# A change to a kernel

A Trainium2 kernel in raw Bass. Each change is traced through the code before it is run; then its result is given, and at the end why.

## The reference

~~~python
import numpy as np
import jax
import jax.numpy as jnp
def _softmax(x, axis=-1):
    return jax.nn.softmax(x, axis=axis)
def _gelu(x):
    return jax.nn.gelu(x, approximate=True)
def _silu(x):
    return jax.nn.silu(x)
def _sigmoid(x):
    return jax.nn.sigmoid(x)
def _layernorm(x, axis=-1, eps=1e-05):
    m = jnp.mean(x, axis=axis, keepdims=True)
    v = jnp.var(x, axis=axis, keepdims=True)
    return (x - m) / jnp.sqrt(v + eps)
def _scatter_add(tgt, idx, src, axis=0):
    return tgt.at[idx].add(src)
def _segment_sum(src, seg, n):
    return jax.ops.segment_sum(src, seg, n)
kernel_name = 'mk_gnn_preln_d1_gnn_r8_358d78'
def setup_inputs(seed: int=0):
    np.random.seed(seed)
    _w = jnp.asarray
    def _rec_inputs():
        import jax
        import jax.numpy as jnp
        _gk = jax.random.key(seed)
        x = -4.129e-05 + 1 * jax.random.normal(jax.random.fold_in(_gk, 1), (6250, 128), jnp.float32)
        src = jax.random.randint(jax.random.fold_in(_gk, 2), (200000,), 0, 6250, jnp.int32)
        dst = jax.random.randint(jax.random.fold_in(_gk, 3), (200000,), 0, 6250, jnp.int32)
        _o = jnp.argsort(dst, stable=True)
        src = src[_o]
        dst = dst[_o]
        edge_type_16 = jax.random.randint(jax.random.fold_in(_gk, 12), (200000,), 0, 16, jnp.int32)
        return (x, src, dst, edge_type_16)
    x, src, dst, edge_type_16 = _rec_inputs()
    def _L0_gnn_setup():
        import jax, jax.numpy as jnp
        import numpy as np
        N_NODES = 6250
        N_REL = 16
        EMB = 128
        N_BASES = 16
        N_EDGES = 125000
        key = jax.random.key(seed)
        ks = jax.random.split(key, 9)
        src = jax.random.randint(ks[0], (N_EDGES,), 0, N_NODES)
        rel = jax.random.randint(ks[1], (N_EDGES,), 0, N_REL)
        dst = jax.random.randint(ks[2], (N_EDGES,), 0, N_NODES)
        embeddings = jax.random.normal(ks[3], (N_NODES, EMB), dtype=jnp.float32)
        tokeys = jax.random.normal(ks[4], (EMB, EMB), dtype=jnp.float32) / np.sqrt(EMB)
        toqueries = jax.random.normal(ks[5], (EMB, EMB), dtype=jnp.float32) / np.sqrt(EMB)
        relations = jax.random.normal(ks[6], (N_REL, EMB), dtype=jnp.float32)
        comps = jax.random.normal(ks[7], (N_REL, N_BASES), dtype=jnp.float32) / np.sqrt(N_BASES)
        bases_w = jax.random.normal(ks[8], (N_BASES, EMB, EMB), dtype=jnp.float32) / np.sqrt(EMB)
        return {'src': src, 'rel': rel, 'dst': dst, 'embeddings': embeddings, 'tokeys': tokeys, 'toqueries': toqueries, 'relations': relations, 'comps': comps, 'bases_w': bases_w}
    _L0_gnn_all = _L0_gnn_setup()
    _L0_gnn_in = {k: v for k, v in _L0_gnn_all.items() if k in ('tokeys', 'toqueries', 'relations', 'comps', 'bases_w')}
    del _L0_gnn_all
    return {'x': x, 'src': src, 'dst': dst, 'edge_type_16': edge_type_16, 'L0_gnn_tokeys': _L0_gnn_in['tokeys'], 'L0_gnn_toqueries': _L0_gnn_in['toqueries'], 'L0_gnn_relations': _L0_gnn_in['relations'], 'L0_gnn_comps': _L0_gnn_in['comps'], 'L0_gnn_bases_w': _L0_gnn_in['bases_w']}
def reference(x, src, dst, edge_type_16, L0_gnn_tokeys, L0_gnn_toqueries, L0_gnn_relations, L0_gnn_comps, L0_gnn_bases_w):
    import jax
    import jax.numpy as jnp
    def _L0_gnn_ref(src, rel, dst, embeddings, tokeys, toqueries, relations, comps, bases_w):
        import jax, jax.numpy as jnp
        import numpy as np
        N_NODES = 6250
        N_REL = 16
        EMB = 128
        N_BASES = 16
        N_EDGES = 125000
        n, e = embeddings.shape
        r = relations.shape[0]
        si, pi, oi = (src, rel, src)
        semb = embeddings[si] @ tokeys.T
        oemb = embeddings[oi] @ toqueries.T
        pemb = relations[pi]
        dots = jnp.sum(semb * pemb * oemb, axis=1) / e
        values = jnp.exp(dots)
        fr = src + n * rel
        to = dst
        rowsum = jax.ops.segment_sum(values, fr, num_segments=r * n)
        values = values / rowsum[fr]
        msgs = values[:, None] * embeddings[to]
        output = jax.ops.segment_sum(msgs, fr, num_segments=r * n)
        output = output.reshape(r, n, e)
        weights = jnp.einsum('rb,bij->rij', comps, bases_w)
        out = jnp.einsum('rij,rnj->ni', weights, output)
        return jax.nn.relu(out)
    h = jnp.maximum(_layernorm(x, axis=-1), 0.0)
    x = x + _L0_gnn_ref(src, edge_type_16, dst, h, L0_gnn_tokeys, L0_gnn_toqueries, L0_gnn_relations, L0_gnn_comps, L0_gnn_bases_w)
    return x
_drawn_inputs = setup_inputs
def setup_inputs(seed=0):
    import zlib
    import numpy as np
    out = dict(_drawn_inputs(seed))
    spreads = {}
    factors = {}
    for name, (base, spread) in spreads.items():
        noise = np.random.default_rng([zlib.crc32(name.encode()), seed]).standard_normal(out[name].shape)
        drawn = base * np.exp(spread * noise) if base else spread * noise
        out[name] = jnp.asarray(drawn.astype(out[name].dtype))
    for name, factor in factors.items():
        out[name] = (out[name] * factor).astype(out[name].dtype)
    return out
~~~

## The kernel

This version passes the check below. Parts that the changes do not touch are left out, as marked.

~~~python
from contextlib import ExitStack
import concourse.bass as bass
from concourse import mybir
from concourse.alu_op_type import AluOpType as ALU
ACT = mybir.ActivationFunctionType
AX = mybir.AxisListType
F32 = mybir.dt.float32
F16 = mybir.dt.float16
BF16 = mybir.dt.bfloat16
I32 = mybir.dt.int32
P = 128
EMB = 128
EPS = 1e-5
def program(nc, x, src, dst, rel, tokeys, toqueries, relations, comps, bases_w, out):
    N = x.shape[0]
    E = src.shape[0]
    R = relations.shape[0]
    NBASE = comps.shape[1]
    assert R == 16 and NBASE == 16 and x.shape[1] == EMB
    NB = -(-N // P)
    LASTN = N - (NB - 1) * P
    EP = 125
    NCOL = E // EP
    TC = 32
    NCH = NCOL // TC
    assert E == EP * NCOL and NCOL == NCH * TC
    WIN = 80
# ... lines 28 to 41 stand in the diff
    EK = EP // 16 * 16
    Z = nc.dram_tensor("Z_messages", (ZROWS, EMB), F32, kind="Internal").ap()
    stream = nc.dram_tensor("bucket_streams", (NREC // P, P), F32, kind="Internal").ap()
    flat = stream.rearrange("(o a) p -> o (a p)", o=1)
    by_window = stream.rearrange("a p -> (a p)").rearrange("(a w) -> a w", w=WIN)
    with ExitStack() as ctx:
        def sb(name, shape, dt):
            return ctx.enter_context(nc.sbuf_tensor(name, shape, dt))
        def sem(name):
            return ctx.enter_context(nc.semaphore(name))
        bank = [ctx.enter_context(nc.psum_tensor(f"bank{i}", [P, 512], F32)) for i in range(8)]
        arena = sb("arena", [P, 3 * G * EMB], F32)
        Q = P // NBASE
        bases = arena[:, 0:EMB * EMB // Q].rearrange("p (h j) -> p h j", j=EMB)
        Gbuf = [arena[:, p * G * EMB:(p + 1) * G * EMB].rearrange("p (k i) -> p k i", k=G) for p in range(2)]
        OW = arena[:, 2 * G * EMB:3 * G * EMB].rearrange("p (k n) -> p k n", k=G)
        marks = arena[0:NB, 2 * G * EMB:3 * G * EMB]
# ... lines 59 to 61 left out
        OHS = [stage[0:EP, 4096 + p * 2048:4096 + (p + 1) * 2048].bitcast(F16)
               [:, 0:TC * WIN].rearrange("p (t s) -> p t s", s=WIN) for p in range(2)]
        OHN = [stage[:, p * G * 64:(p + 1) * G * 64].bitcast(BF16).rearrange("p (k n) -> p k n", k=G) for p in range(2)]
        HALF = NB * R // 2
# ... lines 66 to 90 left out
        identf = sb("identf", [P, P], F32)
# ... lines 92 to 96 left out
        OHB = [sb(f"OHB{p}", [EP, TC, NBP], F16) for p in range(2)]
# ... lines 98 to 108 left out
        ORT = late[:, 0:G // 2 * P].bitcast(BF16).rearrange("p (k e) -> p k e", e=P)
# ... lines 110 to 114 left out
        POS = sb("POS", [NS, NCH + 1], F32)
        POSI = sb("POSI", [NS, 1], I32)
        MX = sb("MX", [NS, 1], F32)
        ENDS = sb("ENDS", [NS, 2], F32)
# ... lines 119 to 126 left out
        QI = sb("QI", [P, 2], I32)
        qmask = sb("qmask", [P, P // NBASE], F32)
        compsB = sb("compsB", [P, R], F32)
        compsD = sb("compsD", [P, P // NBASE, R], F32)
        WT = sb("WT", [P, R, EMB], F32)
        H = sb("H", [P, EMB], F32)
        HT = [sb(f"HT{p}", [P, P], F32) for p in range(2)]
        SO = sb("SO", [P, 2 * P], F32)
# ... lines 135 to 143 stand in the diff
        RI = sb("RI", [P, G], I32)
        IDX = [sb(f"IDX{p}", [P, G], I32) for p in range(2)]
        NLI = sb("NLI", [P, 2, G], I32)
        NLF = sb("NLF", [P, G], BF16)
        INV = sb("INV", [P, G], F32)
        RRF = sb("RRF", [P, G], BF16)
        OHR = [sb(f"OHR{p}", [P, G, R], BF16) for p in range(2)]
# ... lines 151 to 159 left out
        O = [sb(f"O{p}", [P, EMB], F32) for p in range(2)]
        small = M2[0:EP, 0:4, :, :].rearrange("p k x r -> p (k x r)")
        gen_bucket, gen_bw = small[:, 0:NB], small[:, 64:64 + NB]
        gen_r, gen_we = small[:, 128:128 + R], small[:, 160:161]
        gen_node = PR[0][0:EP, :]
        gen_nodeT = HT[0][:, 0:EP]
        gen_rows = SO[0:EP, 0:EMB]
# ... lines 167 to 174 stand in the diff
        s = {n: sem("s_" + n) for n in names}
# ... lines 176 to 181 stand in the diff
        def over_t(ap, n):
            return ap.unsqueeze(2).broadcast_to([ap.shape[0], ap.shape[1], n])
        def over_b(ap, n):
            return ap.unsqueeze(1).broadcast_to([ap.shape[0], n, *ap.shape[1:]])
        def pairs(ap):
            return ap.rearrange("p (c two) -> p c two", two=2)
        def over_pairs(ap, n):
            return ap.unsqueeze(2).broadcast_to([ap.shape[0], ap.shape[1], n, 2])
        NCOUNT = bank[7][0:NS, 0:1]
        S8M = bank[0][0:EP, 0:NG * NS]
        BTM = bank[1][0:EP, 0:NG * NS]
        DM = bank[2][0:WIN, 0:2 * NS]
# ... lines 194 to 196 left out
        TPB = (5, 6, 7)
        LKB = ((0, 1), (6, 7))
# ... lines 199 to 206 left out
        def dyn(i):
            return not isinstance(i, int)
        block = ctx.enter_context(nc.Block())
        @block.sync
        def _(sp):
            ev = lambda a: a.rearrange("(p c) -> p c", p=EP)
            for k, a in enumerate((src, dst, rel)):
                sp.dma_start(raw[k][0:EK, :], ev(a)[0:EK, :]).then_inc(s["edges_in"], 16)
                sp.dma_start(raw[k][EK:EP, :], ev(a)[EK:EP, :]).then_inc(s["edges_in"], 16)
            for k in range(4):
                sp.dma_start(X[:, XB[k]:XB[k + 1], :], x[XB[k] * P:XB[k + 1] * P, :].rearrange("(b p) i -> p b i", p=P))\
                    .then_inc(x_in[k], 16)
                if k == 0:
                    sp.dma_start(bases.rearrange("p h j -> p (h j)"), bases_w.rearrange("b (q h) j -> (b q) (h j)", q=Q))\
                        .then_inc(s["bases_in"], 16)
            sp.wait_ge(s["const"], 1)
            LK = LASTN // 16 * 16
            sp.dma_start(X[0:LK, NB - 1, :], x[(NB - 1) * P:(NB - 1) * P + LK, :]).then_inc(x_in[4], 16)
# ... lines 225 to 231 stand in the diff
                    sp.wait_ge(s["z_sb"], i * 4 + k + 1)
                    sp.dma_start(zr[:, k * 512:(k + 1) * 512], ZS[par][0:n, k * 512:(k + 1) * 512]).then_inc(zst[par], 16)
            LOW = (HOLE - 1) // P // 2
            with sp.Fori(0, LOW) as j:
                store_z(j * 2, 0, 0)
                store_z(j * 2 + 1, 1, 0)
            with sp.Fori(LOW, (NB - 1) // 2) as j:
                store_z(j * 2, 0, 2)
                store_z(j * 2 + 1, 1, 2)
            store_z(NB - 1, 0, 2, LASTN)
            sp.wait_ge(s["scat"], NCH * 16)
# ... lines 243 to 273 stand in the diff
                sp.wait_ge(ost[1], 16 * (NB // 2))
            with sp.If(bad > 0):
                sp.wait_ge(zst[0], 64 * ((NB + 1) // 2))
                sp.wait_ge(zst[1], 64 * (NB // 2))
                for k, a in enumerate((src, dst, rel)):
                    sp.dma_start(raw[k], ev(a)).then_inc(s["g_edges"], 16)
                sp.wait_ge(s["g_out"], 1)
                sp.dma_start(out[0:(NB - 1) * P, :].rearrange("(b p) i -> p b i", p=P), X[:, 0:NB - 1, :])\
                    .then_inc(s["g_stored"], 16)
                sp.dma_start(out[(NB - 1) * P:N, :], X[0:LASTN, NB - 1, :]).then_inc(s["g_stored"], 16)
                sp.wait_ge(s["g_stored"], 32)
        @block.gpsimd
        def _(pool):
# ... lines 287 to 297 left out
            g.memset(before16[:], 1.0)
            g.memset(ones16[:], 1.0)
            g.memset(upto16[:], 16.0)
            g.memset(both[:], 0.0)
            g.memset(spread[:], 0.0)
# ... lines 303 to 309 stand in the diff
            for t, fill in ((identf, 1.0), (ident4k, 4096.0), (ident16, 1.0), (identb, 1.0)):
                g.affine_select(out=t[:], in_=t[:], compare_op=ALU.not_equal, fill=fill, base=0,
                                pattern=[[-1, P]], channel_multiplier=1)
            g.affine_select(out=spread[:], in_=spread[:], compare_op=ALU.not_equal, fill=1.0, base=0,
                            pattern=[[1, NBASE], [0, Q]], channel_multiplier=-1)
            g.affine_select(out=before16[:], in_=before16[:], compare_op=ALU.is_gt, fill=0.0, base=0,
                            pattern=[[1, EP]], channel_multiplier=-1)
# ... lines 317 to 322 left out
            g.affine_select(out=both[:], in_=both[:], compare_op=ALU.not_equal, fill=1.0, base=-NBP,
                            pattern=[[-1, NB]], channel_multiplier=1).then_inc(s["const"], 1)
            g.memset(marks, float(SENT)).then_inc(s["marks_sb"], 1)
            pool.wait_ge(s["wt_mm"], 4)
            for p in range(2):
                g.memset(Gbuf[p], 0.0).then_inc(s["marks_sb"], 1)
# ... lines 329 to 334 left out
            def window_index(i, par):
                if dyn(i) or i >= 2:
                    pool.wait_ge(s["scat"], i * 16 - 16)
                g.tensor_copy(IDXW[par][:], POS[:, bass.ds(i, 1)]).then_inc(s["idxw"], 1)
            def scatter(i, par):
                pool.wait_ge(s["rec_sb"], i + 1)
                pool.wait_ge(s["idxw"], i + 1)
# ... lines 342 to 348 stand in the diff
            def key_query(i, par):
                pool.wait_ge(s["so_sb"], i + 1)
                if dyn(i) or i >= 2:
                    pool.wait_ge(s["rec_mm"], i - 1)
                g.tensor_tensor(PR[par][:], SO[:, 0:P], SO[:, P:2 * P], ALU.mult).then_inc(s["prod"], 1)
# ... lines 354 to 364 left out
            pool.wait_ge(s["zrow"], 16)
            pool.wait_ge(s["nt_row"], 1)
            bad = pool.value_load(ROWI[0:1, 3 * NB:3 * NB + 1], min_val=0, max_val=16 * NB)
            with pool.If(bad < 1):
                def gather(b, par):
                    n = pool.value_load(ROWI[0:1, bass.ds(b, 1)], min_val=FLOOR, max_val=G)
# ... lines 371 to 386 stand in the diff
                gather(0, 0)
                gather(1, 1)
                with pool.Fori(1, (NB - 1) // 2) as j:
                    gather(j * 2, 0)
                    gather(j * 2 + 1, 1)
                gather(NB - 1, 0)
            with pool.If(bad > 0):
                with pool.Fori(0, NCOL) as t:
                    pool.wait_ge(s["g_idx"], t + 1)
                    pool.sem_inc(s["pool_go"], 1)
# ... lines 397 to 399 left out
        def _(dve):
            v = nc.vector
            cnt = {}
            def chain(ins, name):
                cnt[name] = cnt.get(name, 0) + 1
                ins.then_inc(s[name], 1)
                dve.wait_ge(s[name], cnt[name])
            dve.wait_ge(s["edges_in"], 96)
            SRC, DST, REL, A, B = raw
            v.tensor_scalar(A, SRC, 7, None, ALU.logical_shift_right).then_inc(s["edges_done"], 1)
# ... lines 410 to 416 left out
            v.scalar_tensor_tensor(out=B, in0=DST, scalar=BIG, in1=B, op0=ALU.mult, op1=ALU.add).then_inc(s["edges_done"], 1)
# ... lines 418 to 423 left out
            v.tensor_tensor(compsD[:], over_t(qmask[:], R), over_b(compsB[:], Q), ALU.mult).then_inc(s["comps_d"], 1)
# ... lines 425 to 463 left out
            def payload(i, par, k):
                if dyn(i) or i >= 2:
                    dve.wait_ge(s["d_mm"], i - 1)
                half = (hi2, lo2)[k]
# ... lines 468 to 483 left out
                v.tensor_tensor(M[:, :, 36:48], M[:, :, 24:36], M[:, :, 36:48], ALU.add).then_inc(s["half"], 1)
            def offsets(i):
# ... lines 486 to 488 left out
                with nc.allow_low_precision("whole numbers"):
                    v.tensor_reduce(RK16[:], M[:, :, 36:NBP], AX.X, ALU.add).then_inc(s["m_sum"], 1)
            def ranks(i):
# ... lines 492 to 494 left out
                v.tensor_tensor(RK2[:], RK16[:].unsqueeze(2).broadcast_to([EP, TC, 2]), LOC[:, bass.ds(i * TC, TC)].unsqueeze(2).broadcast_to([EP, TC, 2]),
                                ALU.add).then_inc(s["rk"], 1)
            def rank_onehot(i, par):
# ... lines 498 to 500 left out
                v.tensor_tensor(OHS[par].rearrange("p t (c two) -> p t c two", two=2), over_b(pairs(iotaS[:]), TC),
                                over_pairs(RK2[:], WIN // 2), ALU.is_equal).then_inc(s["ohs"], 1)
# ... lines 503 to 521 left out
            run_steps(dve, step, NCH)
            dve.wait_ge(s["pos"], NCH)
            v.tensor_reduce(MX[:], COUNT[:], AX.X, ALU.max).then_inc(s["mx"], 1)
            v.tensor_tensor(ENDS[:, 0:1], POS[:, NCH:NCH + 1], POS[:, 0:1], ALU.subtract).then_inc(s["ends"], 1)
            dve.wait_ge(s["mx"], 1)
            v.tensor_scalar(ENDS[:, 1:2], MX[:], float(WIN), None, ALU.is_gt).then_inc(s["ends"], 1)
# ... lines 528 to 543 stand in the diff
                def records(b):
                    dve.wait_ge(s["rl_t"], b + 1)
                    if dyn(b) or b >= 1:
                        dve.wait_ge(s["dec"], b * 2)
                        dve.wait_ge(s["idx"], b)
                    v.tensor_copy(RI[:], bank[3][:, 0:G]).then_inc(s["ri"], 1)
                def tables(b, par):
                    dve.wait_ge(s["ri"], b + 1)
                    if dyn(b) or b >= 1:
                        dve.wait_ge(s["rrf"], b)
# ... lines 554 to 567 stand in the diff
                        dve.wait_ge(s["ow"], b * 9 - 9)
                        dve.wait_ge(s["ord"], b - 1)
                    v.tensor_tensor(OHR[par][:], over_b(iotaP[:, 0:R], G), over_t(RRF[:], R), ALU.is_equal)\
                        .then_inc(s["ohr"], 1)
                    v.tensor_tensor(OHN[par], over_b(iotaP, G), over_t(NLF[:], P), ALU.is_equal)\
                        .then_inc(s["ohn"], 1)
                def gather_index(b, par):
                    dve.wait_ge(s["ri"], b + 1)
                    if dyn(b) or b >= 2:
                        dve.wait_ge(s["acc"], b - 1)
                    v.tensor_scalar(IDX[par][:], RI[:], 7, None, ALU.logical_shift_right).then_inc(s["idx"], 1)
                def own_counts(b):
                    dve.wait_ge(s["cnt"], b + 1)
                    if dyn(b) or b >= 1:
                        dve.wait_ge(s["cx"], b)
                    for h in range(2):
                        v.tensor_tensor(own8[:, 4 * h:4 * h + 4, :], bank[h][:, :].rearrange("p (t n) -> p t n", t=4),
                                        over_t(T8[:, 4 * h:4 * h + 4], P), ALU.mult).then_inc(s["cm"], 1)
                    dve.wait_ge(s["cm"], b * 2 + 2)
                    if dyn(b) or b >= 1:
                        dve.wait_ge(s["cs"], b)
                    v.tensor_copy(VR[:], V[:, bass.ds(b, 1), :].broadcast_to([P, 8, R])).then_inc(s["vr"], 1)
                    v.tensor_reduce(CX[:], own8.rearrange("p t n -> p n t"), AX.X, ALU.add).then_inc(s["cx"], 1)
                def weights(b, par):
                    dve.wait_ge(s["cs"], b + 1)
                    base = 10 * b
                    def link(ins, k):
                        ins.then_inc(s["w"], 1)
                        dve.wait_ge(s["w"], base + k)
# ... lines 597 to 609 left out
                    for h in range(2):
                        half = slice(64 * h, 64 * h + 64)
                        v.scalar_tensor_tensor(out=BD[half, h, :], in0=W3[half, 0, :], scalar=X3[half, 0:1],
                                               in1=WC[half, 1, :], op0=ALU.mult, op1=ALU.add).then_inc(s["bd"], 1)
                def weighted_onehot(b, par):
                    if dyn(b) or b >= 1:
                        dve.wait_ge(s["acc"], b)
                    for k in range(5):
                        dve.wait_ge(s["lk"], b * 5 + k + 1)
                        for h in range(2 if k < 4 else 1):
                            n = 8 * k + 4 * h
                            v.tensor_tensor(OW[:, n:n + 4, :], OHN[par][:, n:n + 4, :],
                                            bank[LKB[k % 2][h]][:, :].rearrange("p (t n) -> p t n", t=4), ALU.mult)\
                                .then_inc(s["ow"], 1)
                def finish(b, par):
                    dve.wait_ge(s["acc"], b + 1)
# ... lines 626 to 649 left out
                v.tensor_copy(iotaP, iotaN[:]).then_inc(s["iota_p"], 1)
                v.memset(BD[:], 0.0).then_inc(s["iota_p"], 1)
                identt = identf[:].rearrange("p (t r) -> p t r", r=R)
                v.tensor_reduce(CX[:, 0:R], identt.rearrange("p t r -> p r t"), AX.X, ALU.add).then_inc(s["masks"], 1)
                v.tensor_reduce(T8[:], identt, AX.X, ALU.add).then_inc(s["masks"], 1)
                dve.wait_ge(s["masks"], 2)
# ... lines 656 to 661 stand in the diff
                for b in range(2):
                    stepb(b, b, 0)
                with dve.Fori(1, (NB - 1) // 2) as j:
                    stepb(j * 2, 0, j * 16 - 16)
                    stepb(j * 2 + 1, 1, j * 16)
# ... lines 667 to 673 stand in the diff
                chain(v.tensor_scalar(raw[3], raw[1], 12, 1, ALU.logical_shift_right, ALU.logical_shift_left), "g_prep")
                chain(v.tensor_tensor(raw[4], raw[1], raw[3], ALU.add), "g_prep")
                chain(v.tensor_scalar(raw[4], raw[4], 4, None, ALU.logical_shift_left), "g_prep")
                chain(v.tensor_tensor(raw[3], raw[4], raw[2], ALU.bitwise_or), "g_prep")
                chain(v.tensor_copy(gen_rel, raw[2]), "g_prep")
                chain(v.memset(gen_cnt, 0.0), "g_prep")
                chain(v.memset(gen_acc, 0.0), "g_prep")
                dve.sem_inc(s["g_counted"], 2)
                dve.sem_inc(s["g_added"], 2)
                def masks(t, base):
# ... lines 684 to 689 left out
                    dve.wait_ge(s["g_mask"], base + 3)
                    v.tensor_tensor(gen_br, over_t(gen_bucket, R), over_b(gen_r, NB), ALU.mult).then_inc(s["g_mask"], 1)
                    dve.wait_ge(s["g_mask"], base + 4)
# ... lines 693 to 704 left out
                with dve.Fori(0, NCOL) as t:
                    v.tensor_copy(gen_idx, raw[3][:, bass.ds(t, 1)]).then_inc(s["g_idx"], 1)
# ... lines 707 to 728 left out
        def _(act):
# ... lines 730 to 833 left out
            for i in range(NB - 1, NCH + 2):
                step(i, i % 2, (i // 2) * 64)
            act.wait_ge(s["nt_row"], 1)
            bad = act.value_load(ROWI[0:1, 3 * NB:3 * NB + 1], min_val=0, max_val=16 * NB)
            with act.If(bad < 1):
                def spread_relations(b, par):
                    act.wait_ge(s["ohr"], b + 1)
# ... lines 841 to 846 stand in the diff
                        act.wait_ge(s["lk"], b * 5)
                    for k in range(3):
                        n = min(8, G // 2 - 8 * k)
                        a.copy(ORT[:, 8 * k:8 * k + n, :].rearrange("p k e -> p (k e)"),
# ... lines 851 to 856 stand in the diff
                with act.Fori(1, (NB - 1) // 2) as j:
                    bucket(j * 2, 0)
                    bucket(j * 2 + 1, 1)
                bucket(NB - 1, 0)
            with act.If(bad > 0):
                with act.Fori(0, NCOL) as t:
                    act.wait_ge(s["g_turn_mm"], t + 1)
                    a.copy(gen_nodeT, bank[6][:, 0:EP]).then_inc(s["g_turned"], 1)
        @block.tensor
        def _(pe):
            t_ = nc.tensor
# ... lines 868 to 870 left out
            t_.transpose(bank[4][:, P:2 * P], wload[:, 1, :], identf[:]).then_inc(s["kq_t"], 1)
# ... lines 872 to 879 left out
            for h in range(EMB // Q):
                mm = t_.matmul(bank[h // 4][:, (h % 4) * Q * R:(h % 4 + 1) * Q * R], bases[:, h, :],
                               compsD[:].rearrange("p q r -> p (q r)"), start=(h % 4 == 0), stop=True, skip_group_check=True)
                if h % 4 == 3:
                    mm.then_inc(s["wt_mm"], 1)
            pe.wait_ge(s["wt_sb"], 16)
            eye = ident16[0:EP, 0:EP]
            def sums(i, par):
# ... lines 888 to 890 left out
                for j in range(GW):
                    mm = t_.matmul(S8M, eye, OHB[par][:].rearrange("p (h g j) b -> p j g h b", h=2, g=NG)[:, j, :, :, :],
                                   start=(j == 0), stop=(j == GW - 1))
                mm.then_inc(s["s8"], 1)
            def prefix(i):
# ... lines 896 to 903 left out
                for k in range(1, NG):
                    mm = t_.matmul(BTM[:, k * NS:(k + 1) * NS], eye, S8[:, k - 1, :], start=False, stop=(k == NG - 1))
# ... lines 906 to 911 left out
            def compact(i, par):
# ... lines 913 to 916 left out
                for t in range(TC):
                    h = t // HC
                    mm = t_.matmul(DM[:, h * NS:(h + 1) * NS], OHS[par][:, t, :],
# ... lines 920 to 927 left out
            def messages(i, par):
                for k in range(4):
                    if dyn(i) or i >= 1 or k >= 2:
                        pe.wait_ge(s["z_sb"], i * 4 + k - 1)
                    t_.matmul(bank[4 + k % 2][:, :], HT[par][:], WT[:, 4 * k:4 * k + 4, :].rearrange("p r i -> p (r i)"),
                              start=True, stop=True).then_inc(s["z_mm"], 1)
            def records(i, par):
# ... lines 935 to 938 left out
                if dyn(i) or i < NB:
                    pe.wait_ge(s["prod"], i + 1)
# ... lines 941 to 960 left out
            sums(0, 0)
            prefix(0)
            run_steps(pe, step, NCH)
            pe.wait_ge(s["s8_sb"], NCH)
            pe.wait_ge(s["ends"], 2)
# ... lines 966 to 978 stand in the diff
            bad = pe.value_load(ROWI[0:1, 3 * NB:3 * NB + 1], min_val=0, max_val=16 * NB)
            with pe.If(bad < 1):
                def turn_records(b, par, rl_total):
                    pe.wait_ge(rl[par], rl_total)
                    if dyn(b) or b >= 1:
                        pe.wait_ge(s["ri"], b)
                    if dyn(b) or b >= 2:
                        pe.wait_ge(s["w"], b * 10 - 10)
                    pe.sem_inc(s["pe_go"], 1)
                    t_.transpose(bank[3][:, 0:G], RL[par][:], identf[0:G, 0:G]).then_inc(s["rl_t"], 1)
                def tables(b, par):
                    pe.wait_ge(s["ohn"], b + 1)
                    pe.wait_ge(s["ohr"], b + 1)
                    if dyn(b) or b >= 1:
                        pe.wait_ge(s["ow"], b * 9)
                    for k in range(9):
                        n = min(8, G - k // 2 * 8)
                        mm = t_.matmul(bank[k % 2][0:n * R, :],
# ... lines 997 to 999 left out
                    mm.then_inc(s["cnt"], 1)
                    if dyn(b) or b >= 1:
                        pe.wait_ge(s["oht"], b * 3)
                    pe.wait_ge(s["ord"], b + 1)
                    for k in range(G // 2):
                        mm = t_.transpose(bank[TPB[k // 8]][:, :].bitcast(BF16)[:, k % 8 * P:(k % 8 + 1) * P],
                                          ORD[:, 2 * k:2 * k + 2, :, :].rearrange("p k x r -> p (k x r)"), identb[:])
                    mm.then_inc(s["tp"], 1)
                def sum_counts(b):
                    pe.wait_ge(s["v"], NCH)
                    pe.wait_ge(s["cx"], b + 1)
                    if dyn(b) or b + 1 < NB:
                        pe.wait_ge(s["ri"], b + 2)
                    pe.wait_ge(s["vr"], b + 1)
                    t_.matmul(VT, VR[:].rearrange("p t r -> p (t r)"), identf[:], start=True, stop=True)
                    t_.matmul(CNT, RS[:].rearrange("p t r -> p (t r)"), CX[:], start=True, stop=True).then_inc(s["cs"], 1)
                def lookups(b):
                    pe.wait_ge(s["oht"], b * 3 + 3)
                    pe.wait_ge(s["bd"], b * 2 + 2)
                    for k in range(5):
                        if k >= 2:
                            pe.wait_ge(s["ow"], b * 9 + 2 * k - 2)
                        for m in range(4 if k < 4 else 2):
                            mm = t_.matmul(bank[LKB[k % 2][m // 2]][:, m % 2 * 2 * P:(m % 2 + 1) * 2 * P], ORT[:, 4 * k + m, :],
                                           BD[:].rearrange("p t n -> p (t n)"), start=(m % 2 == 0), stop=True,
# ... lines 1025 to 1038 stand in the diff
                        turn_records(b + 1, 1 - par, rl_total)
                    if dyn(b) or b < NB:
                        tables(b, par)
                        sum_counts(b)
                    if dyn(b) or b >= 1:
                        aggregate(b - 1, 1 - par)
# ... lines 1045 to 1054 left out
            with pe.If(bad > 0):
                with pe.Fori(0, NCOL) as t:
                    pe.wait_ge(s["g_mask"], t * 4 + 4)
                    pe.wait_ge(s["g_counted"], t * 2 + 2)
                    for k in range(2):
                        mm = t_.matmul(bank[k][:, 0:HALF], gen_node, gen_br_flat[:, k * HALF:(k + 1) * HALF],
                                       start=True, stop=True)
                    mm.then_inc(s["g_cnt_mm"], 1)
                pe.wait_ge(s["g_counted"], NCOL * 2 + 2)
                with pe.Fori(0, NCOL) as t:
                    pe.wait_ge(s["g_mask"], t * 4 + 4 * NCOL + 4)
                    t_.transpose(bank[6][:, 0:EP], gen_node, identf[0:EP, 0:EP]).then_inc(s["g_turn_mm"], 1)
                    pe.wait_ge(s["g_turned"], t + 1)
                    for k in range(2):
                        mm = t_.matmul(bank[k][0:EP, 0:HALF], gen_nodeT, gen_w[:, k * HALF:(k + 1) * HALF],
                                       start=True, stop=True)
                    mm.then_inc(s["g_lk"], 1)
# ... lines 1072 to 1094 left out
~~~

## The check

Each version is built for the chip and then run in the instruction-level simulator with its race detector on. The run must end, and the outputs must be finite and agree with the reference within bounds. A version can fail by a data race, a semaphore race, a deadlock, NaN or inf, wrong values, a read of memory that it has not written, or a refusal by the build. The simulator fills memory that was never written with NaN and refuses most reads of bytes that still belong to an earlier tile.

## Change 1, to the kernel above

~~~diff
--- before.py
+++ after.py
@@ -28,14 +28,17 @@
     G = 36
     BCAP = G * P
     STRIDE = 2 * BCAP
-    FLOOR = 32
+    FLOOR = 31
+    MOST = (G - 1) * P
     BIG = 2048.0
     NBP = NB + NB % 2
     NS = 2 * NBP
     HC = TC // 2
     GW = 8
     NG = HC // GW
-    NREC = NS * STRIDE + P * WIN
+    TOP = (NS - 1) * STRIDE
+    NREC = -(-(TOP + E + 2 * BCAP) // (8 * WIN)) * 8 * WIN
+    assert NREC % P == 0 and TOP % P == 0
     HOLE = int(2 * BIG) + 1
     SENT = HOLE << 11
     ZROWS = max(N, HOLE + 1) * R + 2 * R
@@ -135,9 +138,12 @@
         PR = [sb(f"PR{p}", [P, P], F32) for p in range(2)]
         V = sb("V", [P, NB, R], F32)
         zrow = sb("zrow", [2 * R, EMB], F32)
-        NT = sb("NT", [NB, 6], F32)
+        NT = sb("NT", [NB, 17], F32)
         NTI = sb("NTI", [NB, 2], I32)
-        ROWI = sb("ROWI", [1, 4 * NB + 1], I32)
+        ROWI = sb("ROWI", [1, 7 * NB + 1], I32)
+        PM = sb("PM", [P, G], F32)
+        LOHI = sb("LOHI", [P, 2 * NB], F32)
+        NX = sb("NX", [NB, 2, P], F32)
         upto16 = sb("upto16", [NB, NB], F32)
         PARI = sb("PARI", [NB, 2], I32)
         RL = [sb(f"RL{p}", [G, P], F32) for p in range(2)]
@@ -167,8 +173,8 @@
         gen_idx = RI[0:EP, 0:1]
         names = """const x_in0 x_in1 x_in2 x_in3 x_in4 w_in bases_in edges_in kq_t kq_sb wt_mm wt_sb comps_d edge edges_done
             dup dense loc stat varr stdd ln ohb s8 s8_sb bt bt_sb ncount own fold half m_sum rk ohs idxw mx pos pay d_mm d_sb rec_mm rec_sb scat
-            h th ht so_mm so_sb prod z_mm z_sb zst0 zst1 zrow v ends ends_mm nt nt_mm nt_row join sp_go marks_sb marks_st
-            rl0 rl1 rl_t ri dec nlf idx inv rrf ohn ohr ord vr cnt cm cx cs masks x3 w w3 bd tp oht lk ow gat0 gat1 acc o ost0 ost1
+            h th ht so_mm so_sb prod z_mm z_sb zst0 zst1 zrow v ends ends_mm nt nt_total nt_mm nt_row shared act_go join sp_go marks_sb marks_st
+            rl0 rl1 rl_t ri dec nlf idx inv rrf ohn ohr ord vr cnt cm cx cs masks x3 w w3 bd tp oht lk ow gat0 gat1 land0 land1 land2 land3 acc o ost0 ost1
             pool_go pe_go iota_p
             g_edges g_prep g_mask g_cnt_mm g_counted g_idx g_rows g_turn_mm g_turned g_lk g_own g_msg
             g_sum_mm g_added g_out g_stored""".split()
@@ -176,6 +182,11 @@
         zst = [s["zst0"], s["zst1"]]
         rl = [s["rl0"], s["rl1"]]
         gat = [s["gat0"], s["gat1"]]
+        land = [s[f"land{k}"] for k in range(4)]
+        GROUP = 8
+        PACED = FLOOR - 1
+        FIRSTK = 1
+        group_tiles = [range(max(FIRSTK, GROUP * q), min(GROUP * (q + 1), PACED)) for q in range(4)]
         ost = [s["ost0"], s["ost1"]]
         x_in = [s[f"x_in{k}"] for k in range(5)]
         XB = [(NB - 1) * k // 4 for k in range(5)]
@@ -225,7 +236,8 @@
             sp.dma_start(X[LK:LASTN, NB - 1, :], x[(NB - 1) * P + LK:N, :]).then_inc(x_in[4], 16)
             sp.dma_start(Z[(HOLE - 1) * R:(HOLE + 1) * R, :], zrow[:, :]).then_inc(s["zrow"], 16)
             sp.wait_ge(s["marks_sb"], 1)
-            sp.dma_start(stream[NBP * STRIDE // P:(NBP + NB) * STRIDE // P, :].rearrange("(b s) p -> b (s p)", s=STRIDE // P)[:, 0:G * P], marks).then_inc(s["marks_st"], 16)
+            sp.dma_start(stream[STRIDE // P:(1 + NB) * STRIDE // P, :].rearrange("(b s) p -> b (s p)", s=STRIDE // P)[:, 0:G * P], marks).then_inc(s["marks_st"], 16)
+            sp.dma_start(stream[TOP // P - 1:TOP // P, :], marks[0:1, 0:P]).then_inc(s["marks_st"], 16)
             def store_z(i, par, skip, n=P):
                 zr = Z[bass.ds(i * (P * R) + skip * R, n * R), :].rearrange("(p r) i -> p (r i)", r=R)
                 for k in range(4):
@@ -243,31 +255,45 @@
             sp.wait_ge(s["nt_row"], 1)
             bad = sp.value_load(ROWI[0:1, 3 * NB:3 * NB + 1], min_val=0, max_val=16 * NB)
             with sp.If(bad < 1):
-                def join_halves(b):
-                    end = sp.value_load(ROWI[0:1, bass.ds(b + 3 * NB + 1, 1)], min_val=0, max_val=NB * STRIDE + BCAP)
-                    sp.dma_start(flat[:, bass.ds(end, BCAP)], flat[:, bass.ds((b + NBP) * STRIDE, BCAP)]).then_inc(s["join"], 16)
-                def bucket(b, par):
+                def join(b, half):
+                    at = sp.value_load(ROWI[0:1, bass.ds(b + (3 + half) * NB + 1, 1)], min_val=0, max_val=TOP + E + P)
+                    sp.dma_start(flat[:, bass.ds(at, BCAP)], flat[:, bass.ds((NS - 1 - half * NBP - b) * STRIDE, BCAP)])\
+                        .then_inc(s["join"], 16)
+                def load_records(b, par):
+                    row = sp.value_load(ROWI[0:1, bass.ds(b + 5 * NB + 1, 1)], min_val=0, max_val=(TOP + E) // P)
+                    sp.dma_start(RL[par][:, :], stream[bass.ds(row, G), :]).then_inc(rl[par], 16)
+                def bucket(b, par, rl_total):
                     if dyn(b) or b < NB:
-                        sp.wait_ge(s["join"], b * 16 + 16)
+                        sp.wait_ge(s["join"], b * 32 + 16)
                         sp.sem_inc(s["sp_go"], 1)
-                        if dyn(b) or b + 1 < NB:
-                            join_halves(b + 1)
+                        if dyn(b) or 1 <= b < NB - 1:
+                            join(b + 1, 0)
+                            sp.wait_ge(s["join"], b * 32 + 32)
+                            sp.sem_inc(s["sp_go"], 1)
                         if dyn(b) or b >= 2:
                             sp.wait_ge(s["rl_t"], b - 1)
                             sp.sem_inc(s["sp_go"], 1)
-                        sp.dma_start(RL[par][:, :], stream[bass.ds(b * (STRIDE // P), G), :]).then_inc(rl[par], 16)
+                        load_records(b, par)
+                    if dyn(b) or b + 1 < NB:
+                        sp.wait_ge(rl[par], rl_total)
+                        sp.sem_inc(s["sp_go"], 1)
+                        if not dyn(b) and b == 0:
+                            join(1, 0)
+                            sp.wait_ge(s["join"], 32)
+                            sp.sem_inc(s["sp_go"], 1)
+                        join(b + 1, 1)
                     if dyn(b) or b >= 2:
                         store_out(b - 2, par)
                 def store_out(b, par, n=P):
                     sp.wait_ge(s["o"], b + 1)
                     sp.dma_start(out[bass.ds(b * P, n), :], O[par][0:n, :]).then_inc(ost[par], 16)
-                join_halves(0)
-                bucket(0, 0)
-                bucket(1, 1)
+                join(0, 1)
+                bucket(0, 0, 16)
+                bucket(1, 1, 16)
                 with sp.Fori(0, (NB - 1) // 2 - 1) as j:
-                    bucket(j * 2 + 2, 0)
-                    bucket(j * 2 + 3, 1)
-                bucket(NB - 1, 0)
+                    bucket(j * 2 + 2, 0, j * 16 + 32)
+                    bucket(j * 2 + 3, 1, j * 16 + 32)
+                bucket(NB - 1, 0, None)
                 store_out(NB - 2, 1)
                 store_out(NB - 1, 0, LASTN)
                 sp.wait_ge(ost[0], 16 * ((NB + 1) // 2))
@@ -303,7 +329,8 @@
             g.iota(QI[:, 0:1], [[0, 1]], base=0, channel_multiplier=1)
             g.iota(PARI[:, 0:1], [[0, 1]], base=0, channel_multiplier=1)
             g.memset(epsc[:], EPS)
-            g.iota(POSI[:], [[0, 1]], base=0, channel_multiplier=STRIDE)
+            g.iota(POSI[:], [[0, 1]], base=TOP, channel_multiplier=-STRIDE)
+            g.iota(PM[:], [[P, G]], base=-P, channel_multiplier=1, allow_small_or_imprecise_dtypes=True)
             g.drain().then_inc(s["const"], 1)
             pool.wait_ge(s["const"], 2)
             g.tensor_copy(POS[:, 0:1], POSI[:])
@@ -342,7 +369,7 @@
                 if dyn(i) or i >= 1:
                     pool.wait_ge(s["scat"], i * 16)
                 else:
-                    pool.wait_ge(s["marks_st"], 16)
+                    pool.wait_ge(s["marks_st"], 32)
                 pool.sem_inc(s["pool_go"], 1)
                 g.indirect_dma_start(by_window, bass.IndirectOffsetOnAxis(IDXW[par][:, 0:1], 1), REC[par][:], None)\
                     .then_inc(s["scat"], 16)
@@ -371,16 +398,25 @@
                     pool.wait_ge(s["idx"], b + 1)
                     if dyn(b) or b >= 2:
                         pool.wait_ge(s["acc"], b - 1)
+                        pool.wait_ge(s["shared"], b - 1)
                     pool.sem_inc(s["pool_go"], 1)
+                    def group_landed(b, q):
+                        pool.wait_ge(land[q], (b + 1) * 16 * len(group_tiles[q]))
+                        pool.sem_inc(s["pool_go"], 1)
                     def tile(k):
+                        if k < PACED and k == group_tiles[k // GROUP][0]:
+                            if k >= 2 * GROUP:
+                                group_landed(b, k // GROUP - 2)
+                            elif dyn(b) or b >= 1:
+                                group_landed(b - 1, k // GROUP + 2)
                         g.indirect_dma_start(Gbuf[par][:, k, :], None, Z, bass.IndirectOffsetOnAxis(IDX[par][:, k:k + 1], 0))\
-                            .then_inc(gat[par], 16)
+                            .then_inc(land[k // GROUP] if k < PACED else gat[par], 16)
                     def tail(k):
                         with pool.If(n > k):
                             tile(k)
                             if k + 1 < G:
                                 tail(k + 1)
-                    for k in range(FLOOR):
+                    for k in range(FIRSTK, FLOOR):
                         tile(k)
                     tail(FLOOR)
                 pool.wait_ge(s["marks_sb"], 3)
@@ -528,16 +564,42 @@
             dve.wait_ge(s["ends_mm"], 1)
             chain(v.tensor_copy(NT[:, 0:1], bank[0][0:NB, 0:1]), "nt")
             chain(v.tensor_scalar(NT[:, 4:5], bank[0][0:NB, 1:2], 1.0, None, ALU.min), "nt")
-            chain(v.tensor_scalar(NTI[:, 0:1], NT[:, 0:1], float(P - 1), None, ALU.add), "nt")
+            col = lambda k: NT[:, k:k + 1]
+            chain(v.tensor_scalar(NTI[:, 0:1], col(0), float(P - 1), None, ALU.add), "nt")
+            chain(v.tensor_scalar(NTI[:, 1:2], NTI[:, 0:1], 7, 7, ALU.logical_shift_right, ALU.logical_shift_left), "nt")
+            chain(v.tensor_tensor(col(5), NTI[:, 1:2], col(0), ALU.subtract), "nt")
+            chain(v.tensor_scalar(col(7), PARI[:, 0:1], 0.0, None, ALU.is_equal), "nt")
+            chain(v.tensor_tensor(col(5), col(5), col(7), ALU.mult), "nt")
+            chain(v.tensor_tensor(col(5), col(5), col(0), ALU.add), "nt")
+            chain(v.tensor_scalar(col(7), col(5), 1.0 / 16.0, None, ALU.mult), "nt")
+            dve.wait_ge(s["nt_total"], 1)
+            chain(v.tensor_copy(col(8), bank[0][0:NB, 2:3]), "nt")
+            chain(v.scalar_tensor_tensor(out=col(9), in0=col(7), scalar=-16.0, in1=col(8), op0=ALU.mult, op1=ALU.add), "nt")
+            chain(v.tensor_scalar(NTI[:, 0:1], col(9), float(P - 1), None, ALU.add), "nt")
             chain(v.tensor_scalar(NTI[:, 1:2], NTI[:, 0:1], 7, None, ALU.logical_shift_right), "nt")
-            chain(v.tensor_scalar(NT[:, 1:2], NTI[:, 1:2], float(FLOOR), None, ALU.max), "nt")
+            chain(v.tensor_scalar(col(15), NTI[:, 1:2], float(TOP // P - 1), None, ALU.add), "nt")
+            chain(v.tensor_scalar(col(10), NTI[:, 1:2], float(P), None, ALU.mult), "nt")
+            chain(v.tensor_tensor(col(11), col(9), col(10), ALU.subtract), "nt")
+            chain(v.tensor_tensor(col(12), col(11), col(0), ALU.add), "nt")
+            chain(v.tensor_scalar(NTI[:, 0:1], col(12), float(P - 1), None, ALU.add), "nt")
+            chain(v.tensor_scalar(NTI[:, 1:2], NTI[:, 0:1], 7, None, ALU.logical_shift_right), "nt")
+            chain(v.tensor_copy(col(16), NTI[:, 1:2]), "nt")
+            chain(v.tensor_scalar(col(1), col(16), 1.0, float(FLOOR), ALU.add, ALU.max), "nt")
             chain(v.tensor_scalar(PARI[:, 1:2], PARI[:, 0:1], 1, None, ALU.bitwise_and), "nt")
-            chain(v.tensor_tensor(NT[:, 3:4], NT[:, 1:2], PARI[:, 1:2], ALU.mult), "nt")
-            chain(v.tensor_tensor(NT[:, 2:3], NT[:, 1:2], NT[:, 3:4], ALU.subtract), "nt")
-            chain(v.tensor_scalar(NT[:, 5:6], NT[:, 0:1], float(BCAP), None, ALU.is_ge), "nt")
-            chain(v.tensor_tensor(NT[:, 4:5], NT[:, 4:5], NT[:, 5:6], ALU.max), "nt")
+            chain(v.tensor_scalar(col(6), col(1), float(PACED), None, ALU.subtract), "nt")
+            chain(v.tensor_tensor(col(3), col(6), PARI[:, 1:2], ALU.mult), "nt")
+            chain(v.tensor_tensor(col(2), col(6), col(3), ALU.subtract), "nt")
+            chain(v.tensor_scalar(col(5), col(0), float(MOST), None, ALU.is_gt), "nt")
+            chain(v.tensor_tensor(col(4), col(4), col(5), ALU.max), "nt")
+            chain(v.tensor_scalar(col(5), ENDS[0:NB, 0:1], float(P), None, ALU.is_lt), "nt")
+            chain(v.tensor_tensor(col(4), col(4), col(5), ALU.max), "nt")
+            chain(v.tensor_scalar(col(13), col(9), float(TOP), None, ALU.add), "nt")
+            chain(v.tensor_tensor(col(14), col(13), ENDS[0:NB, 0:1], ALU.add), "nt")
+            chain(v.tensor_copy(NX[:, 0, :], col(11).broadcast_to([NB, P])), "nt")
+            chain(v.tensor_copy(NX[:, 1, :], col(12).broadcast_to([NB, P])), "nt")
             dve.wait_ge(s["nt_mm"], 1)
-            v.tensor_copy(ROWI[:], bank[7][0:1, 0:4 * NB + 1]).then_inc(s["nt_row"], 1)
+            v.tensor_copy(LOHI[:], bank[7][:, 352:352 + 2 * NB]).then_inc(s["x3"], 1)
+            v.tensor_copy(ROWI[:], bank[7][0:1, 0:7 * NB + 1]).then_inc(s["nt_row"], 1)
             dve.wait_ge(s["nt_row"], 1)
             bad = dve.value_load(ROWI[0:1, 3 * NB:3 * NB + 1], min_val=0, max_val=16 * NB)
             with dve.If(bad < 1):
@@ -554,14 +616,18 @@
                     v.tensor_scalar(NLI[:, 0, :], RI[:], 127, None, ALU.bitwise_and).then_inc(s["dec"], 1)
                     v.tensor_scalar(NLI[:, 1, :], RI[:], 7, R - 1, ALU.logical_shift_right, ALU.bitwise_and)\
                         .then_inc(s["dec"], 1)
-                    v.tensor_scalar(INV[:], RI[:], float(SENT), float(R), ALU.is_equal, ALU.mult).then_inc(s["inv"], 1)
+                    v.tensor_scalar(INV[:], PM[:], LOHI[:, bass.ds(b, 1)], None, ALU.is_lt).then_inc(s["inv"], 1)
+                    dve.wait_ge(s["inv"], b * 2 + 1)
+                    v.scalar_tensor_tensor(out=INV[:], in0=PM[:], scalar=LOHI[:, bass.ds(b + NB, 1)], in1=INV[:],
+                                           op0=ALU.is_ge, op1=ALU.add).then_inc(s["inv"], 1)
                     dve.wait_ge(s["dec"], b * 2 + 2)
-                    dve.wait_ge(s["inv"], b + 1)
+                    dve.wait_ge(s["inv"], b * 2 + 2)
                     if dyn(b) or b >= 1:
                         dve.wait_ge(s["ohn"], b)
                         dve.wait_ge(s["ohr"], b)
                     v.tensor_copy(NLF[:], NLI[:, 0, :]).then_inc(s["nlf"], 1)
-                    v.tensor_tensor(RRF[:], NLI[:, 1, :], INV[:], ALU.add).then_inc(s["rrf"], 1)
+                    v.scalar_tensor_tensor(out=RRF[:], in0=INV[:], scalar=float(R), in1=NLI[:, 1, :], op0=ALU.mult, op1=ALU.add)\
+                        .then_inc(s["rrf"], 1)
                     dve.wait_ge(s["nlf"], b + 1)
                     dve.wait_ge(s["rrf"], b + 1)
                     if dyn(b) or b >= 2:
@@ -656,6 +722,7 @@
                 v.tensor_copy(RS[:], over_b(CX[:, 0:R], 8)).then_inc(s["iota_p"], 1)
                 v.tensor_tensor(X3[:], T8[:, 0:3], T8[:, 4:7], ALU.add).then_inc(s["iota_p"], 1)
                 dve.wait_ge(s["iota_p"], 4)
+                dve.wait_ge(s["x3"], 1)
                 records(0)
                 gather_index(0, 0)
                 tables(0, 0)
@@ -667,7 +734,7 @@
                 for b in (NB - 1, NB):
                     stepb(b, b % 2, (b // 2 - 1 + b % 2) * 16)
             with dve.If(bad > 0):
-                dve.wait_ge(s["marks_st"], 16)
+                dve.wait_ge(s["marks_st"], 32)
                 dve.wait_ge(s["g_edges"], 48)
                 chain(v.tensor_scalar(raw[3], raw[0], P - 1, None, ALU.bitwise_and), "g_prep")
                 chain(v.tensor_copy(gen_nloc, raw[3]), "g_prep")
@@ -841,6 +908,18 @@
                     if dyn(b) or b >= 1:
                         act.wait_ge(s["tp"], b)
                     a.copy(ORD[:], OHR[par][:].unsqueeze(2).broadcast_to([P, G, 4, R])).then_inc(s["ord"], 1)
+                def shared_tile(b, par):
+                    last = act.value_load(ROWI[0:1, bass.ds(b + 6 * NB + 1, 1)], min_val=0, max_val=G - 1)
+                    g_total = act.value_load(ROWI[0:1, bass.ds(b + (1 + par) * NB, 1)], min_val=16 * (FLOOR - PACED), max_val=16 * G * (NB + 1) // 2)
+                    for q in range(4):
+                        act.wait_ge(land[q], (b + 1) * 16 * len(group_tiles[q]))
+                    act.wait_ge(gat[par], g_total)
+                    act.sem_inc(s["act_go"], 1)
+                    if dyn(b) or b >= 1:
+                        act.wait_ge(s["acc"], b)
+                        act.wait_ge(s["shared"], b)
+                    a.copy(Gbuf[1 - par][:, 0, :], Gbuf[par][:, bass.ds(last, 1), :].rearrange("p a i -> p (a i)"))\
+                        .then_inc(s["shared"], 1)
                 def bucket(b, par):
                     act.wait_ge(s["tp"], b + 1)
                     if dyn(b) or b >= 1:
@@ -851,6 +930,7 @@
                                bank[TPB[k]][:, :].bitcast(BF16)[:, 0:n * P]).then_inc(s["oht"], 1)
                     if dyn(b) or b + 1 < NB:
                         spread_relations(b + 1, 1 - par)
+                        shared_tile(b, par)
                 spread_relations(0, 0)
                 bucket(0, 0)
                 bucket(1, 1)
@@ -966,13 +1046,18 @@
             t_.matmul(bank[0][0:NB, 0:2], both[:], ENDS[:], start=True, stop=True).then_inc(s["ends_mm"], 1)
             step(NCH + 1, (NCH + 1) % 2)
             pe.wait_ge(s["ncount"], NCH)
-            pe.wait_ge(s["nt"], 10)
-            t_.transpose(bank[7][0:1, 3 * NB + 1:4 * NB + 1], POS[0:NB, NCH:NCH + 1], identf[0:NB, 0:NB])
+            pe.wait_ge(s["nt"], 9)
+            t_.matmul(bank[0][0:NB, 2:3], upto16[:], NT[:, 7:8], start=True, stop=True).then_inc(s["nt_total"], 1)
+            pe.wait_ge(s["nt"], 33)
             t_.matmul(bank[7][0:1, 0:NB], NT[:, 1:2], identf[0:NB, 0:NB], start=True, stop=True)
             for p in range(2):
                 t_.matmul(bank[7][0:1, (1 + p) * NB:(2 + p) * NB], NT[:, 2 + p:3 + p], upto16[:], start=True, stop=True)
-            t_.matmul(bank[7][0:1, 3 * NB:3 * NB + 1], NT[:, 4:5], upto16[:, NB - 1:NB], start=True, stop=True)\
-                .then_inc(s["nt_mm"], 1)
+            t_.matmul(bank[7][0:1, 3 * NB:3 * NB + 1], NT[:, 4:5], upto16[:, NB - 1:NB], start=True, stop=True)
+            for k in range(4):
+                t_.transpose(bank[7][0:1, (3 + k) * NB + 1:(4 + k) * NB + 1], NT[:, 13 + k:14 + k], identf[0:NB, 0:NB])
+            for k in range(2):
+                mm = t_.matmul(bank[7][:, 352 + k * NB:352 + (k + 1) * NB], NX[:, k, :], identf[0:NB, 0:NB], start=True, stop=True)
+            mm.then_inc(s["nt_mm"], 1)
             pe.wait_ge(s["nt_row"], 1)
             pe.wait_ge(s["rec_sb"], NCH)
             pe.wait_ge(s["v"], NCH)
@@ -1025,14 +1110,23 @@
                                            skip_group_check=True)
                         mm.then_inc(s["lk"], 1)
                 def aggregate(b, par):
-                    g_total = pe.value_load(ROWI[0:1, bass.ds(b + (1 + par) * NB, 1)], min_val=16 * FLOOR, max_val=16 * G * (NB + 1) // 2)
+                    g_total = pe.value_load(ROWI[0:1, bass.ds(b + (1 + par) * NB, 1)], min_val=16 * (FLOOR - PACED), max_val=16 * G * (NB + 1) // 2)
                     pe.wait_ge(s["ow"], b * 9 + 9)
+                    if dyn(b) or b >= 1:
+                        pe.wait_ge(s["o"], b)
+                    def add(k, start=False, stop=False):
+                        return t_.matmul(bank[2][:, 0:EMB], OW[:, k, :], Gbuf[par][:, k, :], start=start, stop=stop)
+                    for q in range(4):
+                        pe.wait_ge(land[q], (b + 1) * 16 * len(group_tiles[q]))
+                        for k in group_tiles[q]:
+                            add(k, start=(k == FIRSTK))
                     pe.wait_ge(gat[par], g_total)
-                    if dyn(b) or b >= 1:
-                        pe.wait_ge(s["o"], b)
-                    for k in range(G):
-                        mm = t_.matmul(bank[2][:, 0:EMB], OW[:, k, :], Gbuf[par][:, k, :],
-                                       start=(k == 0), stop=(k == G - 1))
+                    pe.sem_inc(s["pe_go"], 1)
+                    if dyn(b) or b >= 1:
+                        pe.wait_ge(s["shared"], b)
+                    add(0)
+                    for k in range(PACED, G):
+                        mm = add(k, stop=(k == G - 1))
                     mm.then_inc(s["acc"], 1)
                 def stepb(b, par, rl_total):
                     if dyn(b) or b + 1 < NB:
~~~

### Trace

1. Hunks in order.
 - Constants: `FLOOR` 31, `MOST` 4480, `TOP`, a larger `NREC`.
 - `NT` is 17 wide, `ROWI` 7*NB+1; `PM`, `LOHI`, `NX` are new.
 - Semaphores `nt_total`, `shared`, `act_go`, `land0..3`; `group_tiles`.
 - sync: marks moved, a second marks DMA, `join(b, half)`, new order of join, load, join.
 - gpsimd: `POSI` descends, `PM` iota, `marks_st` 32, paced gathers from tile 1.
 - vector: `nt` chain of 33, `LOHI` copy, `INV` by position, `RRF` fused.
 - scalar: `shared_tile`. tensor: prefix matmul in bank 0, more of bank 7, `aggregate` in groups.

2. Numbers: N=6250, so NB=49, NBP=50, NS=100; E=200000, NCH=50. STRIDE=9216 and TOP=99*9216=912384. 912384+200000+9216=1121600; /640 rounds up to 1753, so NREC=1121920=8765*128=14024*80. Both asserts hold. The highest join end under its limit is TOP+E+P+4608=1117120, inside. The highest record row is 8690, +36=8726, under 8765.

3. Stream s starts at TOP-s*9216. Low half b is index 99-b (51..99); high half b is 49-b (1..49). `(NS - 1 - half * NBP - b) * STRIDE` gives these. Marks cover indices 1..49, exactly the high halves. Row TOP/P-1 gets its own marks row. Both DMAs count on `marks_st`, and only the total of 32 is awaited, so no partial count is used.

4. `nt` count. The first nine are NT0, NT4, NTI0, NTI1, col5, col7, col5, col5, col7, matching `wait_ge(s["nt"], 9)`. Then copy col8 (10), col9, NTI0, NTI1, col15, col10, col11, col12 (17), NTI0, NTI1, col16, col1 (21), PARI, col6, col3, col2 (25), col5, col4, col5, col4 (29), col13, col14, NX, NX (33). This matches 33. The new matmul writes bank 0 after nt 2, when both reads of bank 0 are complete; its `start=True` clears bits and not data, as the Trainium skill's PSUM page says, so the earlier columns are unharmed.

5. Meaning. col5 is the count, padded to 128 for bucket 0 only. col8 is the inclusive sum, so col9 is the exclusive start. col11=start-ceil in (-128,0], col12=col11+count, and row=TOP/128+ceil/128-1. `PM`=128k+p-128 is measured from the same ceil. Valid means col11<=PM<col12: correct. col16=ceil(col12/128) is the last tile. With count<=4480 it is at most 35, so n<=36. A mean count of about 4096 (spread about 64) leaves `bad` at 0.

6. Bank 7: columns 0..147 as before, transposes at 148..343, LOHI at 352..449, all below 512. `ROWI` offsets (3,4,5,6)*NB+1 match columns 13,14,15,16. The LOHI matmul gives out[p,n]=NX[n,p], a legal [49,128]x[49,49]. Values are whole numbers below 2^24. `LOHI` is read only after `wait_ge(s["x3"], 1)`. Whether omitted lines also use `x3` is not visible; the printed ones do not.

7. Does a join destroy live records? Completed joins before bucket b are 1+2b, and the wait is 32b+16.
 - b=0: load at 16, wait rl 16, join(1,0), wait 32, join(1,1), total 48.
 - b=1: wait 48, join(2,0), wait 64, load, wait rl 16, join(2,1), total 80.
 - b=2: wait 80, and rl[0] total 32 at j=0.
 - b=47 (j=22): joins 48, rl[1] total 384=24 loads.
 - b=48: no further join.
 Join (b+1,0) writes from start_{b+1}, where bucket b ends. Join (b+1,1) writes only after load b has landed. All DRAM overlaps are ordered by completion.

8. What does load b read past its own end? For b>=1 it reads bucket b+1's low records, about 500 to 900 of roughly 2000. For b=0 and b=48 it reads the tail of the high-half copy, which is marks. Indices therefore decode to real Z rows, and position masking removes them.

9. Join (b,0) copies 4608 words from a low half holding about 2000 records plus window slack, so its source tail was never written. Do those words reach a computation? They land at start_b+low_b and beyond. Load b-1 stops at most about 900 past start_b, before low_b. Join (b,1) then overwrites start_b+low_b through +4608, beyond the copied tail, before load b. No computation sees them. Whether a plain DRAM-to-DRAM copy of filled words is itself refused remains a risk; the Trainium skill does not say.

10. Gathers. `group_tiles` lengths are 7,8,8,6 (1..29). Tile 30 and the tail go to `gat`, n-30 per bucket, which is col6. Group 2 of b waits for group 0 of b, group 3 for group 1; group 0 of b+1 waits for group 2 of b, group 1 for group 3. Before `land[0]` receives b+1's increments, pool has seen all of b's, and similarly for the other groups. So (b+1)*16*len is met only by full landings, avoiding the shared-semaphore hazard on the DMA page of the Trainium skill. `gat[par]` reuse is gated by `acc`.

11. Shared tile. Bucket b's tile `last` holds the end of b and the start of b+1; ENDS>=128 ensures the low part fills it. If start_{b+1} is aligned, tile 0 of b+1 is wholly masked. ScalarE waits all four lands and gat, then acc>=b, freeing `Gbuf[1-par][:,0]`. Concurrent gathers write tiles >=1 only. Gather b+2 into `Gbuf[par]` waits `shared` b+1, so the source stays. PE reads tile 0 after `shared`>=b. For b=0, tile 0 is the memset zero, ordered before the gathers by `marks_sb` 3. The 48 increments (b=0..47) satisfy aggregate(48).

12. Deadlock? ACT bucket b writes oht and ord(b+1) first, then waits for gather b and aggregate(b-1). PE step b needs the ACT results of bucket b-1 plus shared(b-2), which is already finished, then does aggregate(b-1). Gather b needs acc b-1 and shared(b-2). Lookups(b+1) come after aggregate(b) on PE, so the held ACT does not close a cycle. DVE's idx and tables do not wait on shared(b). sync's store_out(b-2) needs finish(b-2) only, as its wait count shows.

13. PE `aggregate`: start only at k=1, then 2..29, 0, 30..35 with stop at 35. `o`>=b precedes the first write of bank 2. Unused tiles hold finite data against a zero OW. The `INV` overwrite follows `rrf`>=b; the second INV operation waits 2b+1 and RRF waits 2b+2. The scalar operand is an fp32 [128,1], legal.

14. Growth is about 2 KiB per partition and seven semaphores; the space total cannot be formed. The marks buffer shares bytes with OW, but OW is written after records, which follow scat and marks_st 32.

15. Weighing: no printed line yields a race, hang or wrong index. The riskiest access is the ScalarE copy of the shared tile, closed by the land/gat waits before it and by `pool.wait_ge(s["shared"], b - 1)`. The residual risks are the copy of unwritten DRAM words (step 9), space, and omitted uses of `x3`. A pass is forecast.

Verdict before the run: it passes the check (chance of passing: 76 in 100).

### Result

The version produced NaN or inf.

~~~text
NonfiniteError: bucket_streams has 2559 nan elements, 55.533854166666664%
~~~

## Trying a fix

Step 9 named this risk. The 2559 NaN elements of `bucket_streams` are 55.53 percent of 4608, which is `BCAP`: one `join(b, 0)` source with 2049 words written. The low streams need finite marks before the scatters, with both waits on `marks_st` raised.

~~~diff
--- before.py
+++ after.py
@@ -238,4 +238,5 @@
             sp.wait_ge(s["marks_sb"], 1)
             sp.dma_start(stream[STRIDE // P:(1 + NB) * STRIDE // P, :].rearrange("(b s) p -> b (s p)", s=STRIDE // P)[:, 0:G * P], marks).then_inc(s["marks_st"], 16)
+            sp.dma_start(stream[(1 + NBP) * STRIDE // P:(1 + NBP + NB) * STRIDE // P, :].rearrange("(b s) p -> b (s p)", s=STRIDE // P)[:, 0:G * P], marks).then_inc(s["marks_st"], 16)
             sp.dma_start(stream[TOP // P - 1:TOP // P, :], marks[0:1, 0:P]).then_inc(s["marks_st"], 16)
             def store_z(i, par, skip, n=P):
@@ -370,5 +371,5 @@
                     pool.wait_ge(s["scat"], i * 16)
                 else:
-                    pool.wait_ge(s["marks_st"], 32)
+                    pool.wait_ge(s["marks_st"], 48)
                 pool.sem_inc(s["pool_go"], 1)
                 g.indirect_dma_start(by_window, bass.IndirectOffsetOnAxis(IDXW[par][:, 0:1], 1), REC[par][:], None)\
@@ -735,5 +736,5 @@
                     stepb(b, b % 2, (b // 2 - 1 + b % 2) * 16)
             with dve.If(bad > 0):
-                dve.wait_ge(s["marks_st"], 32)
+                dve.wait_ge(s["marks_st"], 48)
                 dve.wait_ge(s["g_edges"], 48)
                 chain(v.tensor_scalar(raw[3], raw[0], P - 1, None, ALU.bitwise_and), "g_prep")
~~~

The new DMA fills the first 4608 words of blocks 51 to 99, so every `join(b, 0)` source is finite. It ends inside `NREC` and overlaps neither other marks DMA. Three DMAs give `marks_st` 48, awaited before the first scatter and by the fallback, and no space is added. What remains is a fault that the early stop hid: an order around `LOHI`, the shared tile, or an omitted use of `x3`. Chance of passing: 80 in 100.

The patched version passed the check.

The run confirms that the low-half source tails were unwritten, and the patch cures that by really filling them; it was not run on a chip. Block 99 needs no marks as a join source, since `join(1, 0)` to `join(48, 0)` read blocks 98 down to 51, so its fill is surplus. The first scatter now also waits for this third marks DMA. The fallback's wait was not tested alone.

## Why change 1 failed

The deciding rule comes from the check's terms and its NaN fill: the source of a plain DMA copy like this one may not contain unwritten words, even if their copies are later overwritten. Before the change only the high halves were copied whole, and the marks filled exactly those.

By the code, a chip would be unharmed for these inputs. At the mean count, load b−1 stops 384 to 511 words past the start of bucket b, give or take the spread, well before the low half ends near 2048. `join(b, 1)` then overwrites the copied tail before load b.

The trace in hindsight. Step 9 reached the place: "its source tail was never written". It then traced only whether those words reach a computation, and wrote that a refusal of the copy itself "remains a risk". It looked only to the Trainium skill for the answer, and the forecast of a pass then counted on such a copy being accepted.

The check's own terms answer the question: they fill unwritten memory with NaN, and list both NaN or inf and "a read of memory that it has not written" as failures. Step 3 matched marks to high halves but did not compare them with the new low-half sources. Step 15 repeated the doubt and still forecast a pass; the patched version marks the low halves too.

Step 8's "about 500 to 900" is also wrong. With a mean count of 4096, the load passes the bucket's end by 4608 − 4096 = 512 words, less 1 to 128 for alignment, since the load starts that far before the bucket, give or take the spread of the count. Step 9 gives its 900 only as an upper bound, and that bound holds.

To carry over. When a change makes a fixed-size DMA copy from a partly filled DRAM region, check that every word of each source was written first. In this checker a later overwrite of the copied tail does not excuse the read.
